# Group normalisation, eight-head self-attention and output projection with residual, per image

A Trainium2 kernel in raw Bass, and a series of changes to it. Each change is traced through the code, then its result is given.

A prologue scales each weight tile, splits it into two F16 parts, transposes the parts through PSUM into `wT`, normalises the first image and projects its first head pair. Each batch then runs four head pairs of 32 steps. In a step the tensor engine issues scores and value matmuls, the scalar engine takes exponentials into `phi` and `p32`, the pool subtracts them into `plo`, and the vector engine evacuates and splits. Projections for the next pair, output transposes and the previous image's output projection are interleaved into the same steps. The engines run from separate queues and are ordered by counting semaphores whose targets `at(k, c)` equal k times the batch index plus c; `yb` is the same buffer as `xs`.

## The inputs

The reference program's inputs, by name, type and shape:

~~~text
x: float32 [16, 512, 32, 32]
L0_conv_w_qkv: float32 [1536, 512]
L0_conv_b_qkv: float32 [1536]
L0_conv_w_proj: float32 [512, 512]
L0_conv_b_proj: float32 [512]
L0_conv_gamma: float32 [512]
L0_conv_beta: float32 [512]
~~~

## The kernel

This version passes the check below.

~~~python
import math
from contextlib import ExitStack
import concourse.bass as bass
from concourse import mybir
F32 = mybir.dt.float32
F32R = mybir.dt.float32r
F16 = mybir.dt.float16
BF16 = mybir.dt.bfloat16
ALU = mybir.AluOpType
ACT = mybir.ActivationFunctionType
AX = mybir.AxisListType
P = 128
BANK = 512
HEADS = 8
GROUPS = 32
EPS = 1e-6
W_UNIT = 256.0
X_UNIT = 32.0
V_UNIT = 1.0 / 256.0
P_UNIT = 16.0
def groupnorm_attention(
    nc: bass.Bass,
    x: bass.AP,
    w_qkv: bass.AP,
    b_qkv: bass.AP,
    w_proj: bass.AP,
    b_proj: bass.AP,
    gamma: bass.AP,
    beta: bass.AP,
    out: bass.AP,
):
    BATCH, C, HI, WI = x.shape
    N = HI * WI
    D = C // HEADS
    CT = C // P
    NT = N // P
    HALVES = N // BANK
    GSIZE = C // GROUPS
    PAIRS = HEADS // 2
    HSTEPS = HALVES * NT
    PSTEPS = 2 * HSTEPS
    STEPS = HEADS * HSTEPS
    WT = 4 * CT
    assert D * 2 == P and CT == PAIRS == 4 and HALVES == 2 and NT == 8
    x_d = x.rearrange("b (t p) h w -> b t p (h w)", p=P)
    out_d = out.rearrange("b (t p) h w -> b t p (h w)", p=P)
    wqkv_d = w_qkv.rearrange("(t p) c -> t p c", p=P)
    wproj_d = w_proj.rearrange("(t p) c -> t p c", p=P)
    with ExitStack() as ctx:
        def sb(name, shape, dt):
            return ctx.enter_context(nc.sbuf_tensor(name, shape, dt))
        def sem(name):
            return ctx.enter_context(nc.semaphore(name))
        xin = sb("xin", [P, CT, N], F32)
        xres = sb("xres", [P, CT, N], F32)
        xs = sb("xs", [P, 2, N], F32)
        xh = sb("xh", [P, 2, CT, N], F16)
        wT = sb("wT", [P, 2, CT, WT * P], F16)
        K1, K2, Q1, Q2 = range(4)
        qk = sb("qk", [P, 2, 2, 4, N], F32R)
        qk32 = sb("qk32", [P, 2, BANK], F32)
        VW = 2 * D + 1
        vb = sb("vb", [P, 2, NT, 2, VW], F16)
        RING = 4
        p32 = sb("p32", [P, RING, BANK], F32)
        phi = sb("phi", [P, RING, BANK], F16)
        plo = sb("plo", [P, RING, BANK], F16)
        on = sb("on", [P, 2, NT, P], F32)
        oT = sb("oT", [P, 2, CT, N], F16)
        yb = xs
        mx2 = sb("mx2", [P, NT, 2], F32)
        nmx = sb("nmx", [P, NT], F32)
        mxp = sb("mxp", [P, 2 * NT], BF16)
        rec = sb("rec", [P, 4], F32)
        bnst = sb("bnst", [P, CT, 2, 6], F32)
        mv = sb("mv", [P, CT, 2], F32)
        gn = sb("gn", [P, 10, CT], F32)
        GMEAN, DEV, SQ, VARC, VAR, RS0, RS1, RS2, RS3, RSTD = range(10)
        n2 = sb("n2", [P, WT], F32)
        bsum = sb("bsum", [P, WT], F32)
        bias = sb("bias", [P, WT], F32)
        bload = sb("bload", [P, WT], F32)
        fsc = sb("fsc", [P, WT], F32)
        rsc = sb("rsc", [P, WT], F32)
        osc = sb("osc", [P, WT], F32)
        vsc = sb("vsc", [P, CT], F32)
        ident32 = sb("ident32", [P, P], F32)
        ident16 = sb("ident16", [P, P], F16)
        identb = sb("identb", [P, P], BF16)
        ones32 = sb("ones32", [P, P], F32)
        gmat = sb("gmat", [P, P], F32)
        mask = sb("mask", [P, NT], F32)
        carrier = sb("carrier", [P, 1], F32)
        halfs = sb("halfs", [P, CT], F32)
        w_nat = xres[:, :, C:2 * C]
        gamma_r, beta_r, vnorm_r, vbias_r = (xres[:, i, 0:C] for i in range(4))
        w_scaled = xs[:, :, C:2 * C]
        diag = on[:, 0, :, :]
        def bank(name):
            return ctx.enter_context(nc.psum_tensor(name, [P, BANK], F32))
        S = [bank("S0"), bank("S1")]
        M = [bank("M0"), bank("M1")]
        O = [bank("O0"), bank("O1")]
        G = [bank("G0"), bank("G1")]
        scrap, scrap2 = O[0][:, 0:C], O[1][:, 0:C]
        s_const = sem("s_const")
        s_made = sem("s_made")
        s_row = sem("s_row")
        s_w = [sem(f"s_w{i}") for i in range(4)]
        s_wg, s_n2, s_f, s_wsc, s_whi, s_wlo, s_wtr, s_wtev_hi, s_wtev_lo = (
            sem(n) for n in ("s_wg", "s_n2", "s_f", "s_wsc", "s_whi", "s_wlo", "s_wtr", "s_wtev_hi", "s_wtev_lo"))
        s_fold = sem("s_fold")
        s_diag, s_rows, s_rowcp = sem("s_diag"), sem("s_rows"), sem("s_rowcp")
        x_loaded = [sem(f"x_loaded{i}") for i in range(CT)]
        res_copied = sem("res_copied")
        bn_done, stats_done, mean_mm, dev_done, var_mm, var_read = (
            sem(n) for n in ("bn_done", "stats_done", "mean_mm", "dev_done", "var_mm", "var_read"))
        gn_link, powered, s_pow = sem("gn_link"), sem("powered"), sem("s_pow")
        xs_done, xhi_done, xh_ready = sem("xs_done"), sem("xhi_done"), sem("xh_ready")
        qk_mm, qk_evac, k_hi, qk_split, q_lo = (
            sem(n) for n in ("qk_mm", "qk_evac", "k_hi", "qk_split", "q_lo"))
        v_mm, v_hi, v_ready = sem("v_mm"), sem("v_hi"), sem("v_ready")
        max_mm, reduced, mx_neg, mx_hi, mx_cast, mx_tr, mx_ready = (
            sem(n) for n in ("max_mm", "reduced", "mx_neg", "mx_hi", "mx_cast", "mx_tr", "mx_ready"))
        scores_mm, exp_done, plo_done, pv_mm = (
            sem(n) for n in ("scores_mm", "exp_done", "plo_done", "pv_mm"))
        o_rec, o_evac = sem("o_rec"), sem("o_evac")
        ot_mm, ot_hi, ot_ready = sem("ot_mm"), sem("ot_hi"), sem("ot_ready")
        y_mm, y_evac = sem("y_mm"), sem("y_evac")
        y_stored = [sem("y_stored0"), sem("y_stored1")]
        TILE_ORDER = [*range(2 * CT, 3 * CT), *range(2 * CT), *range(3 * CT, 4 * CT)]
        def counts(eng, b):
            kept = {}
            def at(k, c):
                if isinstance(b, int):
                    return k * b + c
                if k not in kept:
                    kept[k] = eng.snap(b * k)
                return kept[k] + c
            return at
        def wait(eng, semaphore, count):
            if isinstance(count, int) and count <= 0:
                return
            eng.wait_ge(semaphore, count)
        QK_STEPS = 3
        OT_AT = 4 * QK_STEPS
        V_AT = OT_AT + HALVES
        Y_AT = V_AT + NT
        MX_TR_AT = NT + 1
        block = ctx.enter_context(nc.Block())
        @block.sync
        def _(sp):
            sp.dma_start(gamma_r, gamma.rearrange("(a c) -> a c", a=1).broadcast_to([P, C])).then_inc(s_row, 16)
            sp.dma_start(beta_r, beta.rearrange("(a c) -> a c", a=1).broadcast_to([P, C])).then_inc(s_row, 16)
            sp.dma_start(bload[:, 0:3 * CT], b_qkv.rearrange("(t p) -> p t", p=P),
                         allow_slow_non_contiguous=True).then_inc(s_row, 16)
            sp.dma_start(bload[:, 3 * CT:WT], b_proj.rearrange("(t p) -> p t", p=P),
                         allow_slow_non_contiguous=True).then_inc(s_row, 16)
            def load_w(i):
                t = TILE_ORDER[i]
                if i >= 4:
                    sp.wait_ge(s_wg, 2 * (i - 4) + 2)
                src = wqkv_d[t] if t < 3 * CT else wproj_d[t - 3 * CT]
                sp.dma_start(w_nat[:, i % 4, :], src).then_inc(s_w[i % 4], 16)
            for i in range(4):
                load_w(i)
            for t in range(CT):
                sp.dma_start(xin[:, t, :], x_d[0, t]).then_inc(x_loaded[t], 16)
            for i in range(4, WT):
                load_w(i)
            def store(at, last_b):
                for t in range(CT):
                    wait(sp, y_evac, at(2 * CT, -2 * CT + 2 * t + 2))
                    sp.dma_start(out_d[last_b, t], yb[:, t % 2, :]).then_inc(y_stored[t % 2], 16)
            def batch(b, first=False, last=False):
                at = counts(sp, b)
                if not first:
                    store(at, b - 1)
                if not last:
                    for t in range(CT):
                        wait(sp, res_copied, at(CT, t + 1))
                        sp.dma_start(xin[:, t, :], x_d[b + 1, t]).then_inc(x_loaded[t], 16)
            batch(0, first=True)
            with sp.Fori(1, BATCH - 1) as b:
                batch(b)
            batch(BATCH - 1, last=True)
            store(counts(sp, BATCH), BATCH - 1)
            for i in range(2):
                sp.wait_ge(y_stored[i], 16 * BATCH * CT // 2)
        @block.tensor
        def _(pe):
            def mean_matmul(at, n):
                wait(pe, stats_done, at(1, n + 1))
                nc.tensor.matmul(M[1][:, 0:CT], gmat[:, :], mv[:, :, 0], start=True, stop=True).then_inc(mean_mm, 1)
            def var_matmul(at, n):
                wait(pe, dev_done, at(1, n + 1))
                nc.tensor.matmul(M[1][:, 0:CT], gmat[:, :], gn[:, VARC, :], start=True, stop=True).then_inc(var_mm, 1)
            def project_qk(at, pair, group, part, parts=QK_STEPS):
                col = (pair % PAIRS + PAIRS * (group // 2)) * P
                half = group % 2
                todo = [(k, w, h) for k in range(CT) for w, h in ((0, 0), (0, 1), (1, 0))]
                n = len(todo) // parts
                for i in range(part * n, part * n + n):
                    k, w, h = todo[i]
                    mm = nc.tensor.matmul(G[half][:, :], wT[:, w, k, col:col + P],
                                          xh[:, h, k, half * BANK:(half + 1) * BANK],
                                          start=(i == 0), stop=(i == len(todo) - 1))
                if part == parts - 1:
                    mm.then_inc(qk_mm, 1)
            def project_v(at, pair, mt):
                col = (2 * PAIRS + pair % PAIRS) * P
                dst = G[mt // 4][:, (mt % 4) * P:(mt % 4 + 1) * P]
                todo = [(k, w, h) for k in range(CT) for h, w in ((0, 0), (0, 1), (1, 0))]
                for i, (k, w, h) in enumerate(todo):
                    mm = nc.tensor.matmul(dst, xh[:, h, k, mt * P:(mt + 1) * P], wT[:, w, k, col:col + P],
                                          start=(i == 0), stop=(i == len(todo) - 1))
                if mt % 4 == 3:
                    mm.then_inc(v_mm, 1)
            def max_tiles(at, head, t):
                par, hd = head // 2 % 2, head % 2
                for half in range(HALVES):
                    wait(pe, reduced, at(STEPS, HSTEPS * head + 2 * t + half - 1))
                    nc.tensor.matmul(M[half][:, :], qk[:, par, hd, Q1, t * P:(t + 1) * P],
                                     qk[:, par, hd, K1, half * BANK:(half + 1) * BANK],
                                     start=True, stop=True).then_inc(max_mm, 1)
            def max_transpose(at, head):
                row = 0 if head % 2 else D
                wait(pe, mx_cast, at(HEADS, head + 1))
                dst = M[0][row:row + 2 * NT, 0:P // 2].bitcast(BF16)
                nc.tensor.transpose(dst, mxp[:, :], identb[:, :]).then_inc(mx_tr, 1)
            def scores(at, s):
                head, u = s // HSTEPS, s % HSTEPS
                par, hd, half, mt = head // 2 % 2, head % 2, u // NT, u % NT
                wait(pe, exp_done, at(STEPS, s - 1))
                if u == 0:
                    wait(pe, mx_ready, at(HEADS, head + 1))
                q, k = slice(half * BANK, (half + 1) * BANK), slice(mt * P, (mt + 1) * P)
                nc.tensor.matmul(S[s % 2][:, :], qk[:, par, hd, K1, k], qk[:, par, hd, Q1, q], start=True, stop=False)
                nc.tensor.matmul(S[s % 2][:, :], qk[:, par, hd, K2, k], qk[:, par, hd, Q2, q],
                                 start=False, stop=True).then_inc(scores_mm, 1)
            def values(at, s):
                head, u = s // HSTEPS, s % HSTEPS
                par, hd, half, mt = head // 2 % 2, head % 2, u // NT, u % NT
                if mt == 0:
                    wait(pe, o_evac, at(2 * HEADS, 2 * head + half - 1))
                wait(pe, plo_done, at(STEPS, s + 1))
                for j in range(4):
                    cols = slice(j * P, (j + 1) * P)
                    o = O[half][:, j * (D + 1):(j + 1) * (D + 1)]
                    hi = phi[:, s % RING, cols]
                    nc.tensor.matmul(o, hi, vb[:, par, mt, hd, 0:D + 1],
                                     start=(mt == 0 and j == 0), stop=False, skip_group_check=True)
                    nc.tensor.matmul(o[:, 0:D], hi, vb[:, par, mt, hd, D + 1:VW],
                                     start=False, stop=False, skip_group_check=True)
                    mm = nc.tensor.matmul(o, plo[:, s % RING, cols], vb[:, par, mt, hd, 0:D + 1],
                                          start=False, stop=(mt == NT - 1), skip_group_check=True)
                mm.then_inc(pv_mm, 1)
            def transpose_outputs(at, pair, half):
                wait(pe, o_evac, at(2 * HEADS, 4 * pair + 4))
                for j in range(4):
                    mm = nc.tensor.transpose(G[half][:, j * P:(j + 1) * P], on[:, pair % 2, 4 * half + j, :],
                                             ident32[:, :])
                mm.then_inc(ot_mm, 1)
            def project_out(i):
                t, half = i // 2, i % 2
                col = (3 * CT + t) * P
                todo = [(k, w, h) for k in range(CT) for w, h in ((0, 0), (0, 1), (1, 0))]
                for j, (k, w, h) in enumerate(todo):
                    mm = nc.tensor.matmul(G[half][:, :], wT[:, w, k, col:col + P],
                                          oT[:, h, k, half * BANK:(half + 1) * BANK],
                                          start=(j == 0), stop=(j == len(todo) - 1))
                mm.then_inc(y_mm, 1)
            pe.wait_ge(s_const, 1)
            for i in range(WT):
                if i == CT:
                    pe.wait_ge(s_diag, 1)
                    for j in range(2 * CT):
                        mm = nc.tensor.matmul(M[j // CT][:, (j % CT) * P:(j % CT + 1) * P], ones32[:, :],
                                              diag[:, j, :], start=True, stop=True)
                    mm.then_inc(s_rows, 1)
                pe.wait_ge(s_wlo, i + 1)
                if i >= 2:
                    pe.wait_ge(s_wtev_hi, i - 1)
                    pe.wait_ge(s_wtev_lo, i - 1)
                for dst, src in ((S[i % 2], phi), (G[i % 2], plo)):
                    for k in range(CT):
                        mm = nc.tensor.transpose(dst[:, 0:C // 2].bitcast(F16)[:, k * P:(k + 1) * P], src[:, i % RING, k * P:(k + 1) * P],
                                                 ident16[:, :])
                mm.then_inc(s_wtr, 1)
            at = counts(pe, 0)
            mean_matmul(at, 0)
            var_matmul(at, 0)
            pe.wait_ge(s_wtev_hi, WT)
            pe.wait_ge(s_wtev_lo, WT)
            pe.wait_ge(xh_ready, CT)
            for group in range(4):
                wait(pe, qk_evac, group - 1)
                project_qk(at, 0, group, 0, parts=1)
            for mt in range(NT):
                if mt % 4 == 0:
                    pe.wait_ge(qk_evac, 3 + mt // 4)
                project_v(at, 0, mt)
            pe.wait_ge(qk_split, 4)
            pe.wait_ge(q_lo, 2)
            pe.wait_ge(var_read, 1)
            for t in range(NT):
                max_tiles(at, 0, t)
            max_transpose(at, 0)
            scores(at, 0)
            scores(at, 1)
            def batch(b, first=False, last=False):
                at = counts(pe, b)
                for p in range(PAIRS):
                    has_next = not (last and p == PAIRS - 1)
                    has_prev = not (first and p == 0)
                    for t in range(PSTEPS):
                        s = PSTEPS * p + t
                        head, u = s // HSTEPS, s % HSTEPS
                        more = has_next or head < HEADS - 1
                        if s + 2 < STEPS or not last:
                            scores(at, s + 2)
                        if t == 0:
                            wait(pe, v_ready, at(2 * PAIRS, 2 * p + 2))
                        if u == 0 and more:
                            if (head + 1) % 2 == 0:
                                wait(pe, qk_split, at(4 * PAIRS, 4 * (p + 1) + 4))
                                wait(pe, q_lo, at(2 * PAIRS, 2 * (p + 1) + 2))
                            if p == 2 and t == HSTEPS and not last:
                                wait(pe, var_read, at(1, 2))
                        if u < NT and more:
                            max_tiles(at, head + 1, u)
                        if u == MX_TR_AT and more:
                            max_transpose(at, head + 1)
                        if t < OT_AT and has_next:
                            group, part = t // QK_STEPS, t % QK_STEPS
                            if part == 0:
                                if group >= 2:
                                    wait(pe, qk_evac, at(4 * PAIRS, 4 * (p + 1) + group - 1))
                                elif p == 1 and not first:
                                    wait(pe, y_evac, at(2 * CT, -1 + group))
                                else:
                                    wait(pe, v_ready, at(2 * PAIRS, 2 * p + group + 1))
                                if group == 0 and p == PAIRS - 1:
                                    wait(pe, xh_ready, at(CT, 2 * CT))
                            project_qk(at, p + 1, group, part)
                        if OT_AT <= t < V_AT and has_prev:
                            half = t - OT_AT
                            if has_next:
                                wait(pe, qk_evac, at(4 * PAIRS, 4 * (p + 1) + 3 + half))
                            else:
                                wait(pe, v_ready, at(2 * PAIRS, 2 * p + half + 1))
                            transpose_outputs(at, p - 1, half)
                        if V_AT <= t < Y_AT and has_next:
                            mt = t - V_AT
                            if mt % 4 == 0:
                                if has_prev:
                                    wait(pe, ot_ready, at(2 * PAIRS, 2 * (p - 1) + mt // 4 + 1))
                                else:
                                    wait(pe, qk_evac, at(4 * PAIRS, 4 * (p + 1) + 3 + mt // 4))
                            project_v(at, p + 1, mt)
                        if Y_AT <= t < Y_AT + 2 * CT and p == 0 and not first:
                            i = t - Y_AT
                            if i < 2:
                                wait(pe, v_ready, at(2 * PAIRS, 2 + i + 1))
                            else:
                                wait(pe, y_evac, at(2 * CT, -2 * CT + i - 1))
                            if i < 2:
                                wait(pe, ot_ready, at(2 * PAIRS, 0))
                            project_out(i)
                        if p == 2 and t == NT + 2 and not last:
                            wait(pe, reduced, at(STEPS, HSTEPS * (head + 1) + HSTEPS))
                            mean_matmul(at, 1)
                        if p == 2 and t == NT + 5 and not last:
                            var_matmul(at, 1)
                        values(at, s)
            batch(0, first=True)
            with pe.Fori(1, BATCH - 1) as b:
                batch(b)
            batch(BATCH - 1, last=True)
            at = counts(pe, BATCH)
            for half in range(HALVES):
                pe.wait_ge(ot_ready, 2 * PAIRS * BATCH - 4 + half + 1)
                transpose_outputs(at, -1, half)
            for i in range(2 * CT):
                if i < 2:
                    pe.wait_ge(ot_ready, 2 * PAIRS * BATCH)
                else:
                    pe.wait_ge(y_evac, 2 * CT * (BATCH - 1) + i - 1)
                project_out(i)
        @block.scalar
        def _(act):
            def evac_qk(at, pair, group):
                t = pair % PAIRS + PAIRS * (group // 2)
                n = 4 * pair + group
                wait(act, qk_mm, at(4 * PAIRS, n + 1))
                wait(act, qk_split, at(4 * PAIRS, n - 1))
                wait(act, q_lo, at(2 * PAIRS, 2 * pair + max(0, group - 1)))
                nc.scalar.activation(qk32[:, group % 2, :], G[group % 2][:, :], ACT.Identity,
                                     bias=bias[:, t:t + 1], scale=osc[:, t:t + 1]).then_inc(qk_evac, 1)
            def evac_v(at, pair, i):
                wait(act, v_mm, at(2 * PAIRS, 2 * pair + i + 1))
                wait(act, pv_mm, at(STEPS, PSTEPS * (pair - 1)))
                dst = vb[:, pair % 2, 4 * i:4 * i + 4, :, 0:D]
                src = G[i][:, :].rearrange("p (m h d) -> p m h d", m=4, h=2)
                nc.scalar.mul(dst, src, V_UNIT).then_inc(v_hi, 1)
            def evac_ot(at, pair, half):
                wait(act, ot_mm, at(2 * PAIRS, 2 * pair + half + 1))
                if pair == 0:
                    wait(act, y_mm, at(2 * CT, 0))
                nc.scalar.copy(oT[:, 0, pair % PAIRS, half * BANK:(half + 1) * BANK], G[half][:, :]).then_inc(ot_hi, 1)
            for i in range(WT):
                t = TILE_ORDER[i]
                act.wait_ge(s_wg, 2 * i + 1)
                if i >= 1:
                    act.wait_ge(s_n2, i)
                nc.scalar.activation(scrap2, xs[:, i % 2, 0:C], ACT.Square, accum_out=n2[:, t:t + 1]).then_inc(s_n2, 1)
                act.wait_ge(s_f, i + 1)
                if i >= 2:
                    act.wait_ge(s_wlo, i - 1)
                nc.scalar.activation(w_scaled[:, i % 2, :], xs[:, i % 2, 0:C], ACT.Copy,
                                     scale=fsc[:, t:t + 1]).then_inc(s_wsc, 1)
                act.wait_ge(s_wsc, i + 1)
                if i >= RING:
                    act.wait_ge(s_wtr, i - RING + 1)
                nc.scalar.copy(phi[:, i % RING, :], w_scaled[:, i % 2, :]).then_inc(s_whi, 1)
                act.wait_ge(s_wtr, i + 1)
                src = S[i % 2][:, 0:C // 2].bitcast(F16).rearrange("p (k n) -> p k n", k=CT)
                nc.scalar.copy(wT[:, 0, :, t * P:(t + 1) * P], src).then_inc(s_wtev_hi, 1)
            at = counts(act, 0)
            for group in range(4):
                evac_qk(at, 0, group)
            evac_v(at, 0, 0)
            evac_v(at, 0, 1)
            def batch(b, first=False, last=False):
                at = counts(act, b)
                for p in range(PAIRS):
                    has_next = not (last and p == PAIRS - 1)
                    has_prev = not (first and p == 0)
                    for t in range(PSTEPS):
                        s = PSTEPS * p + t
                        wait(act, scores_mm, at(STEPS, s + 1))
                        wait(act, pv_mm, at(STEPS, s + 1 - RING))
                        for dst in (phi, p32):
                            e = nc.scalar.activation(dst[:, s % RING, :], S[s % 2][:, :], ACT.Exp,
                                                     bias=math.log(P_UNIT), scale=float(D) ** -0.5)
                        e.then_inc(exp_done, 1)
                        f = t - 2
                        if 0 <= f < OT_AT and f % QK_STEPS == QK_STEPS - 1 and has_next:
                            evac_qk(at, p + 1, f // QK_STEPS)
                        if OT_AT <= f < V_AT and has_prev:
                            evac_ot(at, p - 1, f - OT_AT)
                        if f in (V_AT + 3, V_AT + 7) and has_next:
                            evac_v(at, p + 1, (f - V_AT) // 4)
            batch(0, first=True)
            with act.Fori(1, BATCH - 1) as b:
                batch(b)
            batch(BATCH - 1, last=True)
            at = counts(act, BATCH)
            evac_ot(at, -1, 0)
            evac_ot(at, -1, 1)
        @block.vector
        def _(dve):
            fold = [0]
            def link(ins):
                fold[0] += 1
                ins.then_inc(s_fold, 1)
                dve.wait_ge(s_fold, fold[0])
            LINKS = 8
            def group_stats(at, n):
                for t in range(CT):
                    wait(dve, x_loaded[t], at(16, 16 * n + 16))
                    for half in range(2):
                        last = nc.vector.bn_stats(bnst[:, t, half, :], xin[:, t, half * BANK:(half + 1) * BANK])
                last.then_inc(bn_done, 1)
                wait(dve, bn_done, at(1, n + 1))
                nc.vector.memset(carrier[:, :], 0.0)
                for t in range(CT):
                    last = nc.vector.bn_aggr(mv[:, t, :], bnst[:, t, :, :].rearrange("p a b -> p (a b)"))
                last.then_inc(stats_done, 1)
            def gn_wait(at, n, i):
                wait(dve, gn_link, at(LINKS, LINKS * n + i))
            def group_deviation(at, n):
                wait(dve, mean_mm, at(1, n + 1))
                nc.vector.tensor_copy(gn[:, GMEAN, :], M[1][:, 0:CT]).then_inc(gn_link, 1)
                gn_wait(at, n, 1)
                nc.vector.tensor_tensor(gn[:, DEV, :], mv[:, :, 0], gn[:, GMEAN, :], ALU.subtract).then_inc(gn_link, 1)
                gn_wait(at, n, 2)
                nc.vector.tensor_tensor(gn[:, SQ, :], gn[:, DEV, :], gn[:, DEV, :], ALU.mult).then_inc(gn_link, 1)
                gn_wait(at, n, 3)
                nc.vector.tensor_tensor(gn[:, VARC, :], gn[:, SQ, :], mv[:, :, 1], ALU.add).then_inc(dev_done, 1)
            def group_rstd(at, n):
                wait(dve, var_mm, at(1, n + 1))
                nc.vector.tensor_scalar(gn[:, VAR, :], M[1][:, 0:CT], EPS, None, ALU.add).then_inc(var_read, 1)
                wait(dve, var_read, at(1, n + 1))
                wait(dve, powered, at(1, n + 1))
                nc.vector.tensor_tensor(gn[:, RS1, :], gn[:, RS0, :], gn[:, RS0, :], ALU.mult).then_inc(gn_link, 1)
                gn_wait(at, n, 4)
                nc.vector.tensor_tensor(gn[:, RS2, :], gn[:, RS1, :], gn[:, VAR, :], ALU.mult).then_inc(gn_link, 1)
                gn_wait(at, n, 5)
                nc.vector.tensor_scalar(gn[:, RS3, :], gn[:, RS2, :], -0.5 * X_UNIT, 1.5 * X_UNIT,
                                        ALU.mult, ALU.add).then_inc(gn_link, 1)
                gn_wait(at, n, 6)
                nc.vector.tensor_tensor(gn[:, RSTD, :], gn[:, RS0, :], gn[:, RS3, :], ALU.mult).then_inc(gn_link, 1)
                gn_wait(at, n, 7)
                nc.vector.tensor_copy(gn[:, SQ, :], gn[:, RSTD, :]).then_inc(gn_link, 1)
                gn_wait(at, n, 8)
            def normalise(at, n, t):
                if t < 2:
                    wait(dve, y_stored[t], at(32, 32 * (n - 1)))
                wait(dve, xh_ready, at(CT, CT * n + t - 1))
                nc.vector.tensor_scalar(xs[:, t % 2, :], xin[:, t, :], gn[:, GMEAN, t:t + 1], gn[:, RSTD, t:t + 1],
                                        ALU.subtract, ALU.mult).then_inc(xs_done, 1)
                wait(dve, xs_done, at(CT, CT * n + t + 1))
                nc.vector.tensor_copy(xh[:, 0, t, :], xs[:, t % 2, :]).then_inc(xhi_done, 1)
                wait(dve, xhi_done, at(CT, CT * n + t + 1))
                nc.vector.tensor_tensor(xh[:, 1, t, :], xs[:, t % 2, :], xh[:, 0, t, :], ALU.subtract).then_inc(xh_ready, 1)
            def split_qk(at, pair, group):
                par, half = pair % 2, group % 2
                cols = slice(half * BANK, (half + 1) * BANK)
                n = 4 * pair + group
                wait(dve, qk_evac, at(4 * PAIRS, n + 1))
                wait(dve, scores_mm, at(STEPS, PSTEPS * (pair - 1)))
                a, b = qk32[0:D, half, :], qk32[D:P, half, :]
                if group < 2:
                    nc.vector.tensor_copy(qk[0:D, par, 0, Q1, cols], a)
                    nc.vector.tensor_copy(qk[D:P, par, 0, Q1, cols], a)
                    nc.vector.tensor_copy(qk[0:D, par, 1, Q1, cols], b)
                    nc.vector.tensor_copy(qk[D:P, par, 1, Q1, cols], b).then_inc(qk_split, 1)
                else:
                    nc.vector.tensor_copy(qk[0:D, par, 0, K1, cols], a)
                    nc.vector.tensor_copy(qk[0:D, par, 0, K2, cols], a)
                    nc.vector.tensor_copy(qk[D:P, par, 1, K1, cols], b)
                    nc.vector.tensor_copy(qk[D:P, par, 1, K2, cols], b).then_inc(k_hi, 1)
                    wait(dve, k_hi, at(2 * PAIRS, 2 * pair + half + 1))
                    nc.vector.tensor_tensor(qk[D:P, par, 0, K1, cols], a, qk[0:D, par, 0, K1, cols].bitcast(F32),
                                            ALU.subtract)
                    nc.vector.tensor_tensor(qk[0:D, par, 1, K1, cols], b, qk[D:P, par, 1, K1, cols].bitcast(F32),
                                            ALU.subtract).then_inc(qk_split, 1)
            def split_v(at, pair, i):
                wait(dve, v_hi, at(2 * PAIRS, 2 * pair + i + 1))
                v = vb[:, pair % 2, 4 * i:4 * i + 4, :, :].rearrange("p m h c -> p (m h) c")
                src = G[i][:, :].rearrange("p (m d) -> p m d", d=D)
                nc.vector.scalar_tensor_tensor(out=v[:, :, D + 1:VW], in0=src, scalar=V_UNIT, in1=v[:, :, 0:D],
                                               op0=ALU.mult, op1=ALU.subtract).then_inc(v_ready, 1)
            def split_ot(at, pair, half):
                cols = slice(half * BANK, (half + 1) * BANK)
                wait(dve, ot_hi, at(2 * PAIRS, 2 * pair + half + 1))
                nc.vector.tensor_tensor(oT[:, 1, pair % PAIRS, cols], G[half][:, :], oT[:, 0, pair % PAIRS, cols],
                                        ALU.subtract).then_inc(ot_ready, 1)
            def reduce_tiles(at, head, t):
                if t == 0:
                    wait(dve, mx_neg, at(HEADS, head))
                for half in range(HALVES):
                    wait(dve, max_mm, at(STEPS, HSTEPS * head + 2 * t + half + 1))
                    nc.vector.reduce_max(mx2[:, t, half:half + 1], M[half][:, :], AX.X).then_inc(reduced, 1)
            def cast_maxima(at, head):
                wait(dve, reduced, at(STEPS, HSTEPS * head + HSTEPS))
                wait(dve, mx_tr, at(HEADS, head))
                nc.vector.tensor_reduce(nmx[:, :], mx2[:, :, :], AX.X, ALU.max, negate=True).then_inc(mx_neg, 1)
                wait(dve, mx_neg, at(HEADS, head + 1))
                nc.vector.tensor_copy(mxp[:, 0:NT], nmx[:, :]).then_inc(mx_hi, 1)
                wait(dve, mx_hi, at(HEADS, head + 1))
                nc.vector.tensor_tensor(mxp[:, NT:2 * NT], nmx[:, :], mxp[:, 0:NT], ALU.subtract).then_inc(mx_cast, 1)
            def place_maxima(at, head):
                par, hd = head // 2 % 2, head % 2
                row = 0 if hd else D
                wait(dve, mx_tr, at(HEADS, head + 1))
                src = M[0][row:row + 2 * NT, 0:P // 2].bitcast(BF16).unsqueeze(1).broadcast_to([2 * NT, NT, P])
                dst = qk[row:row + 2 * NT, par, hd, Q2, :].rearrange("p (t n) -> p t n", n=P)
                nc.vector.tensor_tensor(dst, src, mask[row:row + 2 * NT, :].unsqueeze(2).broadcast_to([2 * NT, NT, P]), ALU.mult).then_inc(mx_ready, 1)
            def outputs(at, head, half):
                par, hd = head // 2 % 2, head % 2
                n = 2 * head + half
                o = O[half][:, 0:4 * (D + 1)].rearrange("p (j c) -> p j c", c=D + 1)
                wait(dve, pv_mm, at(STEPS, NT * (n + 1)))
                wait(dve, o_evac, at(2 * HEADS, n))
                nc.vector.reciprocal(rec[:, :], o[:, :, D]).then_inc(o_rec, 1)
                wait(dve, o_rec, at(2 * HEADS, n + 1))
                wait(dve, ot_mm, at(2 * PAIRS, 2 * (head // 2 - 1)))
                nc.vector.tensor_tensor(on[:, par, 4 * half:4 * half + 4, hd * D:(hd + 1) * D], o[:, :, 0:D],
                                        rec[:, :].unsqueeze(2).broadcast_to([P, 4, D]), ALU.mult).then_inc(o_evac, 1)
            def finish(at, i, ends=False):
                t, half = i // 2, i % 2
                cols = slice(half * BANK, (half + 1) * BANK)
                wait(dve, y_mm, at(2 * CT, -2 * CT + i + 1))
                if i == 0:
                    wait(dve, xh_ready, at(CT, 0))
                if t >= 2 or ends:
                    wait(dve, y_stored[t % 2], at(32, -16 if t >= 2 else -32))
                nc.vector.scalar_tensor_tensor(out=yb[:, t % 2, cols], in0=G[half][:, :],
                                               scalar=osc[:, 3 * CT + t:3 * CT + t + 1], in1=xres[:, t, cols],
                                               op0=ALU.mult, op1=ALU.add).then_inc(y_evac, 1)
            def keep_residual(at, t):
                wait(dve, y_evac, at(2 * CT, 0))
                nc.vector.tensor_scalar(xres[:, t, :], xin[:, t, :], bias[:, 3 * CT + t:3 * CT + t + 1], None,
                                        ALU.add).then_inc(res_copied, 1)
            dve.wait_ge(s_row, 64)
            for i in range(WT):
                t = TILE_ORDER[i]
                row, brow = (gamma_r, beta_r) if t < 3 * CT else (vnorm_r, vbias_r)
                dve.wait_ge(s_w[i % 4], 16 * (i // 4 + 1))
                if i >= 2:
                    dve.wait_ge(s_wsc, i - 1)
                if i == 3 * CT:
                    dve.wait_ge(s_rowcp, 1)
                nc.vector.tensor_tensor(xs[:, i % 2, 0:C], w_nat[:, i % 4, :], row, ALU.mult).then_inc(s_wg, 1)
                dve.wait_ge(s_wg, 2 * i + 1)
                nc.vector.tensor_tensor_reduce(out=scrap, in0=w_nat[:, i % 4, :], in1=brow, scale=1.0, scalar=0.0,
                                               op0=ALU.mult, op1=ALU.add, accum_out=bsum[:, t:t + 1]).then_inc(s_wg, 1)
                dve.wait_ge(s_wg, 2 * i + 2)
                link(nc.vector.tensor_tensor(bias[:, t:t + 1], bsum[:, t:t + 1], bload[:, t:t + 1], ALU.add))
                dve.wait_ge(s_pow, i + 1)
                nc.vector.tensor_scalar(fsc[:, t:t + 1], rsc[:, t:t + 1], 1e15, W_UNIT, ALU.min, ALU.mult).then_inc(s_f, 1)
                dve.wait_ge(s_f, i + 1)
                link(nc.vector.reciprocal(rsc[:, t:t + 1], fsc[:, t:t + 1]))
                link(nc.vector.tensor_scalar(osc[:, t:t + 1], rsc[:, t:t + 1], 1.0 / X_UNIT, None, ALU.mult))
                if 2 * CT <= t < 3 * CT:
                    link(nc.vector.tensor_scalar(vsc[:, t - 2 * CT:t - 2 * CT + 1], rsc[:, t:t + 1],
                                                 W_UNIT, None, ALU.mult))
                if i == CT - 1:
                    dve.wait_ge(s_const, 1)
                    for j in range(2 * CT):
                        col = vsc[:, j:j + 1] if j < CT else bias[:, CT + j:CT + j + 1]
                        last = nc.vector.tensor_scalar(diag[:, j, :], ident32[:, :], col, None, ALU.mult)
                    last.then_inc(s_diag, 1)
                if i == CT:
                    dve.wait_ge(s_rows, 1)
                    nc.vector.tensor_copy(vnorm_r, M[0][:, :])
                    nc.vector.tensor_copy(vbias_r, M[1][:, :]).then_inc(s_rowcp, 1)
                dve.wait_ge(s_whi, i + 1)
                if i >= RING:
                    dve.wait_ge(s_wtr, i - RING + 1)
                nc.vector.tensor_tensor(plo[:, i % RING, :], w_scaled[:, i % 2, :], phi[:, i % RING, :],
                                        ALU.subtract).then_inc(s_wlo, 1)
                dve.wait_ge(s_wtr, i + 1)
                src = G[i % 2][:, 0:C // 2].bitcast(F16).rearrange("p (k n) -> p k n", k=CT)
                nc.vector.tensor_copy(wT[:, 1, :, t * P:(t + 1) * P], src).then_inc(s_wtev_lo, 1)
            at = counts(dve, 0)
            group_stats(at, 0)
            group_deviation(at, 0)
            group_rstd(at, 0)
            dve.wait_ge(s_wlo, WT)
            dve.wait_ge(s_wsc, WT)
            for t in range(CT):
                normalise(at, 0, t)
            for group in range(4):
                split_qk(at, 0, group)
            split_v(at, 0, 0)
            split_v(at, 0, 1)
            for t in range(NT):
                reduce_tiles(at, 0, t)
            cast_maxima(at, 0)
            place_maxima(at, 0)
            def batch(b, first=False, last=False):
                at = counts(dve, b)
                for p in range(PAIRS):
                    has_next = not (last and p == PAIRS - 1)
                    has_prev = not (first and p == 0)
                    for t in range(PSTEPS):
                        s = PSTEPS * p + t
                        head, u = s // HSTEPS, s % HSTEPS
                        more = has_next or head < HEADS - 1
                        if s % NT == 0 and (s > 0 or not first):
                            outputs(at, (s // NT - 1) // 2, (s // NT - 1) % 2)
                        if u < NT and more:
                            reduce_tiles(at, head + 1, u)
                        if u == NT and more:
                            cast_maxima(at, head + 1)
                        if u == NT + 1 and more:
                            place_maxima(at, head + 1)
                        f = t - 2
                        if 0 <= f < OT_AT and f % QK_STEPS == QK_STEPS - 1 and has_next:
                            split_qk(at, p + 1, f // QK_STEPS)
                        if OT_AT <= f < V_AT and has_prev:
                            split_ot(at, p - 1, f - OT_AT)
                        if f in (V_AT + 3, V_AT + 7) and has_next:
                            split_v(at, p + 1, (f - V_AT) // 4)
                        if Y_AT <= t - 1 < Y_AT + 2 * CT and p == 0 and not first:
                            finish(at, t - 1 - Y_AT)
                        if p == 1 and NT + 2 <= t < NT + 2 + CT:
                            keep_residual(at, t - NT - 2)
                        if not last:
                            if p == 1 and t == PSTEPS - NT:
                                group_stats(at, 1)
                            if p == 2 and t == NT + 3:
                                group_deviation(at, 1)
                            if p == 2 and t == NT + 6:
                                group_rstd(at, 1)
                            if p == 2 and t in (Y_AT + 1, Y_AT + 3, Y_AT + 5, Y_AT + 7):
                                if t == Y_AT + 1:
                                    wait(dve, v_mm, at(2 * PAIRS, 2 * PAIRS))
                                normalise(at, 1, (t - Y_AT - 1) // 2)
            batch(0, first=True)
            with dve.Fori(1, BATCH - 1) as b:
                batch(b)
            batch(BATCH - 1, last=True)
            at = counts(dve, BATCH)
            outputs(at, -1, 1)
            split_ot(at, -1, 0)
            split_ot(at, -1, 1)
            for i in range(2 * CT):
                finish(at, i, ends=True)
        @block.gpsimd
        def _(pool):
            made = [0]
            def then(ins):
                made[0] += 1
                ins.then_inc(s_made, 1)
                pool.wait_ge(s_made, made[0])
            def constant(tile, value):
                then(nc.gpsimd.memset(tile, value))
            def select(tile, op, fill, base, pattern, mult):
                then(nc.gpsimd.affine_select(out=tile, in_=tile, compare_op=op, fill=fill, base=base,
                                             pattern=pattern, channel_multiplier=mult))
            for ident in (ident32, ident16, identb):
                constant(ident[:, :], 0.0)
                select(ident[:, :], ALU.not_equal, 1.0, 0, [[-1, P]], 1)
            constant(ones32[:, :], 1.0)
            constant(gmat[:, :], 1.0 / GSIZE)
            gm = gmat[:, :].rearrange("p (g e) -> p g e", e=GSIZE)
            select(gm, ALU.is_ge, 0.0, 0, [[-GSIZE, P // GSIZE], [0, GSIZE]], 1)
            select(gm, ALU.is_ge, 0.0, GSIZE - 1, [[GSIZE, P // GSIZE], [0, GSIZE]], -1)
            constant(mask[:, :], 0.0)
            for first_row in (0, NT, D, D + NT):
                select(mask[:, :], ALU.not_equal, 1.0, -first_row, [[-1, NT]], 1)
            for par in range(2):
                for hd, rows in ((0, slice(D, P)), (1, slice(0, D))):
                    constant(qk[rows, par, hd, K2, :].bitcast(F32), 1.0)
                    constant(qk[rows, par, hd, Q2, :].bitcast(F32), 0.0)
            constant(vb[:, :, :, :, D:D + 1], 1.0)
            nc.gpsimd.memset(halfs[:, :], -0.5).then_inc(s_const, 1)
            pool.wait_ge(s_const, 1)
            def split_q(at, pair, group):
                par, cols = pair % 2, slice(group * BANK, (group + 1) * BANK)
                wait(pool, qk_split, at(4 * PAIRS, 4 * pair + group + 1))
                nc.gpsimd.tensor_tensor(qk[0:D, par, 0, Q2, cols], qk32[0:D, group, :],
                                        qk[0:D, par, 0, Q1, cols].bitcast(F32), ALU.subtract)
                nc.gpsimd.tensor_tensor(qk[D:P, par, 1, Q2, cols], qk32[D:P, group, :],
                                        qk[D:P, par, 1, Q1, cols].bitcast(F32), ALU.subtract).then_inc(q_lo, 1)
            for i in range(WT):
                t = TILE_ORDER[i]
                pool.wait_ge(s_n2, i + 1)
                nc.gpsimd.tensor_tensor(rsc[:, t:t + 1], n2[:, t:t + 1], halfs[:, 0:1], ALU.pow).then_inc(s_pow, 1)
            def power(at, n):
                wait(pool, var_read, at(1, n + 1))
                nc.gpsimd.tensor_tensor(gn[:, RS0, :], gn[:, VAR, :], halfs[:, :], ALU.pow).then_inc(powered, 1)
            at = counts(pool, 0)
            power(at, 0)
            split_q(at, 0, 0)
            split_q(at, 0, 1)
            pool.wait_ge(q_lo, 2)
            def batch(b, first=False, last=False):
                at = counts(pool, b)
                for p in range(PAIRS):
                    has_next = not (last and p == PAIRS - 1)
                    for t in range(PSTEPS):
                        s = PSTEPS * p + t
                        wait(pool, exp_done, at(STEPS, s + 1))
                        nc.gpsimd.tensor_tensor(plo[:, s % RING, :], p32[:, s % RING, :], phi[:, s % RING, :],
                                                ALU.subtract).then_inc(plo_done, 1)
                        f = t - 2
                        if p == 2 and t == NT + 6 and not last:
                            power(at, 1)
                        if has_next and f in (QK_STEPS - 1, 2 * QK_STEPS - 1):
                            wait(pool, plo_done, at(STEPS, s + 1))
                            split_q(at, p + 1, f // QK_STEPS)
                            wait(pool, q_lo, at(2 * PAIRS, 2 * (p + 1) + f // QK_STEPS + 1))
            batch(0, first=True)
            with pool.Fori(1, BATCH - 1) as b:
                batch(b)
            batch(BATCH - 1, last=True)
_INS = ["x", "L0_conv_w_qkv", "L0_conv_b_qkv", "L0_conv_w_proj", "L0_conv_b_proj", "L0_conv_gamma", "L0_conv_beta"]
def kernel(**inputs):
    import numpy as _np
    import concourse.bacc as _bacc
    from concourse import mybir as _mybir
    from concourse.bass_utils import run_bass_kernel_spmd as _run
    nc = _bacc.Bacc("TRN2", target_bir_lowering=False, num_devices=1)
    arrays, args = {}, []
    for name in _INS:
        a = _np.ascontiguousarray(inputs[name])
        arrays[f"in_{name}_dram"] = a
        args.append(nc.dram_tensor(f"in_{name}_dram", a.shape, _mybir.dt.from_np(a.dtype), kind="ExternalInput").ap())
    shape = _np.asarray(inputs["x"]).shape
    args.append(nc.dram_tensor("out_0_dram", shape, _mybir.dt.float32, kind="ExternalOutput").ap())
    groupnorm_attention(nc, *args)
    r = _run(nc, [arrays], core_ids=[0])
    return r.results[0]["out_0_dram"]
~~~

## The check

Each version is built for the chip and then run in the instruction-level simulator with its race detector on. The run must end, and the outputs must be finite and agree with the reference within bounds. A version can fail by a data race (a PSUM bank conflict among them), a semaphore race, a deadlock, NaN or inf, wrong values, a read of memory that it has not written, or a refusal by the build. The simulator fills memory that was never written with NaN and refuses most reads of bytes that still belong to an earlier tile.

## Change 1, to the kernel above

~~~diff
--- before.py
+++ after.py
@@ -90,7 +90,6 @@
         ones32 = sb("ones32", [P, P], F32)
         gmat = sb("gmat", [P, P], F32)
         mask = sb("mask", [P, NT], F32)
-        carrier = sb("carrier", [P, 1], F32)
         halfs = sb("halfs", [P, CT], F32)
         w_nat = xres[:, :, C:2 * C]
         gamma_r, beta_r, vnorm_r, vbias_r = (xres[:, i, 0:C] for i in range(4))
@@ -394,7 +393,10 @@
                 n = 4 * pair + group
                 wait(act, qk_mm, at(4 * PAIRS, n + 1))
                 wait(act, qk_split, at(4 * PAIRS, n - 1))
-                wait(act, q_lo, at(2 * PAIRS, 2 * pair + max(0, group - 1)))
+                if group < 2:
+                    wait(act, q_lo, at(2 * PAIRS, 2 * pair - (0 if group == 0 else 0)))
+                else:
+                    wait(act, q_lo, at(2 * PAIRS, 2 * pair + group - 1))
                 nc.scalar.activation(qk32[:, group % 2, :], G[group % 2][:, :], ACT.Identity,
                                      bias=bias[:, t:t + 1], scale=osc[:, t:t + 1]).then_inc(qk_evac, 1)
             def evac_v(at, pair, i):
@@ -473,7 +475,6 @@
                         last = nc.vector.bn_stats(bnst[:, t, half, :], xin[:, t, half * BANK:(half + 1) * BANK])
                 last.then_inc(bn_done, 1)
                 wait(dve, bn_done, at(1, n + 1))
-                nc.vector.memset(carrier[:, :], 0.0)
                 for t in range(CT):
                     last = nc.vector.bn_aggr(mv[:, t, :], bnst[:, t, :, :].rearrange("p a b -> p (a b)"))
                 last.then_inc(stats_done, 1)
@@ -579,14 +580,13 @@
                 wait(dve, ot_mm, at(2 * PAIRS, 2 * (head // 2 - 1)))
                 nc.vector.tensor_tensor(on[:, par, 4 * half:4 * half + 4, hd * D:(hd + 1) * D], o[:, :, 0:D],
                                         rec[:, :].unsqueeze(2).broadcast_to([P, 4, D]), ALU.mult).then_inc(o_evac, 1)
-            def finish(at, i, ends=False):
+            def finish(at, i):
                 t, half = i // 2, i % 2
                 cols = slice(half * BANK, (half + 1) * BANK)
                 wait(dve, y_mm, at(2 * CT, -2 * CT + i + 1))
                 if i == 0:
                     wait(dve, xh_ready, at(CT, 0))
-                if t >= 2 or ends:
-                    wait(dve, y_stored[t % 2], at(32, -16 if t >= 2 else -32))
+                wait(dve, y_stored[t % 2], at(32, -32 + 16 * (t // 2)))
                 nc.vector.scalar_tensor_tensor(out=yb[:, t % 2, cols], in0=G[half][:, :],
                                                scalar=osc[:, 3 * CT + t:3 * CT + t + 1], in1=xres[:, t, cols],
                                                op0=ALU.mult, op1=ALU.add).then_inc(y_evac, 1)
@@ -699,7 +699,7 @@
             split_ot(at, -1, 0)
             split_ot(at, -1, 1)
             for i in range(2 * CT):
-                finish(at, i, ends=True)
+                finish(at, i)
         @block.gpsimd
         def _(pool):
             made = [0]
@@ -748,7 +748,6 @@
             power(at, 0)
             split_q(at, 0, 0)
             split_q(at, 0, 1)
-            pool.wait_ge(q_lo, 2)
             def batch(b, first=False, last=False):
                 at = counts(pool, b)
                 for p in range(PAIRS):
~~~

The change removes `carrier` and its memset, rewrites the `q_lo` wait in `evac_qk` as two branches, makes `finish` wait on `y_stored` for every `t`, and drops `pool.wait_ge(q_lo, 2)`. Two things are to be checked: whether every `y_stored` count in `finish` is reachable and covers earlier stores of `yb`, and whether each access to `Q2` and `qk32` stays ordered after the prologue's `split_q` calls.

`store` issues two DMAs per output from each slot of `yb`, and each adds 16 to that slot's `y_stored`. At batch count b the wait for `t` of 0 or 1 is 32b - 32, every store of earlier outputs. SP issues the last of them in its batch b - 1, once `y_evac` reaches 8(b - 1) from that batch's eight `finish` calls. For `t` of 2 or 3 it is 32b - 16, adding tile `t - 2` of the same output, whose `finish` calls come first. All counts are reachable and complete.

The prologue's `split_q` calls read `qk32` and write `Q2` of parity 0. PE passes `pe.wait_ge(q_lo, 2)` before any `scores`. The two branches in `evac_qk` still yield 2·pair for groups 0 and 1, then 2·pair + 1 and 2·pair + 2, so each `qk32` half is overwritten after its reader. `place_maxima` for head 0 writes rows 64 to 79, disjoint from rows 0 to 63. The pool's next `split_q` uses parity 1 and is followed by a wait for `q_lo` of 3, before parity 0 returns. `bn_done` still precedes `bn_aggr`.

Verdict: it passes the check.

Result: the version passed the check.

## Change 2, to the kernel above

~~~diff
--- before.py
+++ after.py
@@ -579,14 +579,13 @@
                 wait(dve, ot_mm, at(2 * PAIRS, 2 * (head // 2 - 1)))
                 nc.vector.tensor_tensor(on[:, par, 4 * half:4 * half + 4, hd * D:(hd + 1) * D], o[:, :, 0:D],
                                         rec[:, :].unsqueeze(2).broadcast_to([P, 4, D]), ALU.mult).then_inc(o_evac, 1)
-            def finish(at, i, ends=False):
+            def finish(at, i):
                 t, half = i // 2, i % 2
                 cols = slice(half * BANK, (half + 1) * BANK)
                 wait(dve, y_mm, at(2 * CT, -2 * CT + i + 1))
                 if i == 0:
                     wait(dve, xh_ready, at(CT, 0))
-                if t >= 2 or ends:
-                    wait(dve, y_stored[t % 2], at(32, -16 if t >= 2 else -32))
+                wait(dve, y_stored[t % 2], at(32, -32 + 16 * (t // 2)))
                 nc.vector.scalar_tensor_tensor(out=yb[:, t % 2, cols], in0=G[half][:, :],
                                                scalar=osc[:, 3 * CT + t:3 * CT + t + 1], in1=xres[:, t, cols],
                                                op0=ALU.mult, op1=ALU.add).then_inc(y_evac, 1)
@@ -699,7 +698,7 @@
             split_ot(at, -1, 0)
             split_ot(at, -1, 1)
             for i in range(2 * CT):
-                finish(at, i, ends=True)
+                finish(at, i)
         @block.gpsimd
         def _(pool):
             made = [0]
~~~

The change drops the `ends` parameter of `finish` and replaces its conditional `y_stored` wait by one that every call makes, with a count computed from `t`. Two things are to be checked: whether the count for `t` of 2 or 3 covers the store of the tile that last used that `yb` slot, and whether the count for `t` of 0 or 1 is reachable in every batch.

Tile `t` is stored from `yb[:, t % 2, :]`, so slot 0 serves tiles 0 and 2, slot 1 tiles 1 and 3, and each store adds 16 to `y_stored[t % 2]`. At batch count b the earlier outputs have contributed 32b - 32. For `t` of 2 or 3 the new count is 32b - 32 + 16, which also includes tile `t - 2` of the same output, the slot's last user. That store waits for `y_evac` from the earlier `finish` calls. Tile `t`'s own store cannot inflate the count, because it waits for the `y_evac` of this call.

For `t` of 0 or 1 the count is 32b - 32. `finish` is skipped in the first batch, so the smallest value is 0 at b = 1. In general SP issues the last of the needed stores in its batch b - 1, released by `y_evac` of 8(b - 1), which the eight `finish` calls of that batch supply. The final calls use b = BATCH and ask 32·BATCH - 32, fed the same way. Each count is reached with no help from the call that waits.

Verdict: it passes the check.

Result: the version passed the check.

## Change 3, to the kernel above

~~~diff
--- before.py
+++ after.py
@@ -424,8 +424,8 @@
                     act.wait_ge(s_wtr, i - RING + 1)
                 nc.scalar.copy(phi[:, i % RING, :], w_scaled[:, i % 2, :]).then_inc(s_whi, 1)
                 act.wait_ge(s_wtr, i + 1)
-                src = S[i % 2][:, 0:C // 2].bitcast(F16).rearrange("p (k n) -> p k n", k=CT)
-                nc.scalar.copy(wT[:, 0, :, t * P:(t + 1) * P], src).then_inc(s_wtev_hi, 1)
+                src = S[i % 2][:, :].bitcast(F16).rearrange("p (a k n) -> p a k n", a=2, k=CT)
+                nc.scalar.copy(wT[:, 0, :, t * P:(t + 1) * P], src[:, 0]).then_inc(s_wtev_hi, 1)
             at = counts(act, 0)
             for group in range(4):
                 evac_qk(at, 0, group)
~~~

The change has the scalar engine's `wT` copy view the whole of `S[i % 2]` as two F16 parts and read `src[:, 0]`, instead of slicing `S[i % 2]` before the bitcast. Two things are to be checked: whether `src[:, 0]` names exactly the columns that the `phi` transposes write, and whether its `k` and `n` dimensions match the order in which `wT[:, 0]` is filled.

`CT * P` makes C equal to 512, and a bank `S[i % 2]` has 512 F32 columns, so the bitcast gives 1024 F16 columns. With `a=2` and `k=CT`, n is 128, and `a` is the outermost factor: `src[:, 0]` is F16 columns 0 to 511. The `phi` transposes write `dst[:, 0:C // 2].bitcast(F16)[:, k * P:(k + 1) * P]`, that is 256 F32 columns seen as 512 F16 columns, filled by k of 0 to 3. The two sets are equal, and columns 512 to 1023 are not read. `act.wait_ge(s_wtr, i + 1)` orders the read after the transposes, and PE at iteration i + 2 waits for `s_wtev_hi` of i + 1 before rewriting the bank.

In `src[:, 0]`, element (k, n) lies at column 128k + n, where transpose k put its output. The destination `wT[:, 0, :, t * P:(t + 1) * P]` has dimensions 128, 4, 128, with k in the middle. Block k therefore lands in `wT[:, 0, k, ...]`, which `project_qk` pairs with `xh[:, h, k, ...]`.

Verdict: it passes the check.

Result: the version passed the check.

## Change 4, to the kernel above

~~~diff
--- before.py
+++ after.py
@@ -699,7 +699,7 @@
             split_ot(at, -1, 0)
             split_ot(at, -1, 1)
             for i in range(2 * CT):
-                finish(at, i, ends=True)
+                finish(at, i)
         @block.gpsimd
         def _(pool):
             made = [0]
~~~

The change calls `finish` after the last batch without `ends=True`, so those calls wait on `y_stored` only when `t` is 2 or 3. Two things are to be checked: whether the earlier stores from `yb` are ordered before the final `finish` calls for `t` of 0 and 1 by some other wait, and whether the wait for `t` of 2 and 3 covers the store that last read the slot.

`yb = xs`, and in its last batch SP issues four stores of output BATCH - 2: tiles 0 and 2 from slot 0, tiles 1 and 3 from slot 1. When they finish, each `y_stored` stands at 32(BATCH - 1). In that batch the vector engine waits on `y_stored[0]` only in `finish` for `t` of 2, with `at(32, -16)`, or 32(BATCH - 1) - 16. That covers tile 0's store but not tile 2's. The wait in `normalise` sits under `if not last:` and last asked for 32(BATCH - 2).

The final `finish(at, 0)` has `ends` false and `t` 0, so it waits for `y_mm` and `xh_ready`. PE and the vector engine raise those, and neither count depends on tile 2's store. The Trainium skill, DMA: Bandwidth & Descriptors, makes the full completion semaphore the evidence that a DMA is done. The write to slot 0 of `xs` is thus unordered against tile 2's store, one increment of 16 short. Slot 1 has the same fault, met later at `t` of 1.

For `t` of 2 or 3, 32·BATCH - 16 covers the final output's tile `t - 2`, so that place holds. The write for `t` of 0 is a data race.

Verdict: it fails with a data race.

Result: the version failed with a data race.

~~~text
RaceCondition: Single-core race (core 0)
WRITE(xs) without proper synchronization with prior op READ(xs) that updates y_stored0 to 480, but this WRITE only waited on y_stored0 >= 464. The prior op is SDMA packets on HWDGE queue of SP (qSPDynamicHW) engines 0,1,2,3,4,5,6,7,8,9,10,11,12,13,14,15 (#142 on engine 0).
Prior Instruction I-178 :  SP DMACopy wait:S[y_evac]>=118 out=[dt.float32@out_0_dram_set+7602176:[[1024, 128], [1, 1024]]] in=[dt.float32@xs_set:[[2048, 128], [1, 1024]]] queue=qSPDynamicHW mode=Copy oob_is_err=True cce_op=AluOpType.bypass single_packet=False ant_dge_precooked=True  update:S[y_stored0]+=16
[cut]
~~~

## Change 5, on top of change 1

~~~diff
--- before.py
+++ after.py
@@ -324,7 +324,7 @@
                             if (head + 1) % 2 == 0:
                                 wait(pe, qk_split, at(4 * PAIRS, 4 * (p + 1) + 4))
                                 wait(pe, q_lo, at(2 * PAIRS, 2 * (p + 1) + 2))
-                            if p == 2 and t == HSTEPS and not last:
+                            if p == 2 and t == HSTEPS:
                                 wait(pe, var_read, at(1, 2))
                         if u < NT and more:
                             max_tiles(at, head + 1, u)
@@ -748,6 +748,7 @@
             power(at, 0)
             split_q(at, 0, 0)
             split_q(at, 0, 1)
+            pool.wait_ge(q_lo, 2)
             def batch(b, first=False, last=False):
                 at = counts(pool, b)
                 for p in range(PAIRS):
~~~

The change makes the tensor engine wait on `var_read` at `p == 2`, `t == HSTEPS` in the last batch too, and restores `pool.wait_ge(q_lo, 2)`. Two things are to be checked: whether `var_read` is incremented often enough to reach `at(1, 2)` in every batch that waits for it, and whether the prologue's `split_q` calls raise `q_lo` to 2.

`var_read` is incremented in `group_rstd`, which runs once in the prologue and once per batch under `if not last:`. Over the whole kernel it reaches 1 + (BATCH - 1) = BATCH. The wait asks `at(1, 2)`, or b + 2. In a batch that is not the last, the prologue plus b + 1 calls supply b + 2. With b = BATCH - 1 the wait asks BATCH + 1, one more than all increments.

PE stops there at step 2 · 32 + 16 = 80, having issued `scores(at, s + 2)` for step 82, so `scores_mm` stops at `at(STEPS, 83)`. The scalar engine parks on `at(STEPS, 84)` before its next exponential, and the pool parks on `exp_done` at the same count. The vector engine parks in `reduce_tiles` for head 6, on `max_mm` of `at(STEPS, 97)`, whose matmuls stand behind PE's wait. No `group_rstd` lies ahead in this batch, so nothing releases PE and every engine stays parked.

In the prologue each of the two `split_q` calls adds 1 to `q_lo`, so `pool.wait_ge(q_lo, 2)` passes. The `var_read` wait alone deadlocks the kernel.

Verdict: it deadlocks.

Result: the version deadlocked.

~~~text
DeadlockException: Deadlock detected!
simulate(): machine quiescent with 29 timeline(s) still parked — deadlock:
  core 0 I-12248: parked on SemWait { wait: SyncWait { sync_type: semaphore, id: 152, ant_name: Some("scores_mm"), wait_mode: sem_ge_imm, wait_value: Some(2004), wait_reg: None }, receive_overhead_ns: 4 }
  core 0 I-15030: parked on SemWait { wait: SyncWait { sync_type: semaphore, id: 145, ant_name: Some("max_mm"), wait_mode: sem_ge_imm, wait_value: Some(2017), wait_reg: None }, receive_overhead_ns: 7 }
  core 0 I-15032: parked on DeviceAcquire { device: Engine { engine: DVE, component: WAIT_STAGE }, role: OTHER, parts: DeviceParts { mask: 65535, mode: 0 } }
  core 0 I-15034: parked on DeviceAcquire { device: Engine { engine: DVE, component: WAIT_STAGE }, role: OTHER, parts: DeviceParts { mask: 65535, mode: 0 } }
[cut]
~~~

## Change 6, to the kernel above

~~~diff
--- before.py
+++ after.py
@@ -585,8 +585,7 @@
                 wait(dve, y_mm, at(2 * CT, -2 * CT + i + 1))
                 if i == 0:
                     wait(dve, xh_ready, at(CT, 0))
-                if t >= 2 or ends:
-                    wait(dve, y_stored[t % 2], at(32, -16 if t >= 2 else -32))
+                wait(dve, y_stored[t % 2], at(32, -32 + 16 * (t // 2)))
                 nc.vector.scalar_tensor_tensor(out=yb[:, t % 2, cols], in0=G[half][:, :],
                                                scalar=osc[:, 3 * CT + t:3 * CT + t + 1], in1=xres[:, t, cols],
                                                op0=ALU.mult, op1=ALU.add).then_inc(y_evac, 1)
~~~

The change makes the `y_stored` wait in `finish` unconditional, with a count computed from `t // 2`, and keeps the `ends` parameter, which the body no longer reads. Two things are to be checked: whether the stores needed for each count can be issued before the `finish` call that waits for them, and whether each count covers the last store from `yb[:, t % 2]`.

`store` sends tile `t` after `y_evac` reaches `at(2 * CT, -2 * CT + 2 * t + 2)`, that is after both halves of tile `t`. For `t` of 0 or 1 at batch count b, the wait of 32b - 32 needs the stores of outputs up to b - 2. Their last `y_evac` target, 8(b - 1), is met by `finish` calls of the previous batch. For `t` of 2 or 3, 32b - 16 needs also tile `t - 2` of this output, whose two `finish` calls precede. SP first issues any loads of its batch b - 1, which need `res_copied` of up to 4b, supplied by `keep_residual` in the vector engine's batch b - 1.

Each slot takes two stores per output, 16 each. 32b - 32 ends with tile 2 or 3 of the previous output, and 32b - 16 ends with tile 0 or 1 of this one: in both cases the slot's last store. The Trainium skill, DMA: Bandwidth & Descriptors, warns that a later DMA in flight on the same semaphore can fill a count early. Here the slot's next store waits for this call's own `y_evac`, so each count equals everything issued and is met only when all of it is done.

Verdict: it passes the check.

Result: the version passed the check.

## Change 7, on top of change 1

~~~diff
--- before.py
+++ after.py
@@ -281,9 +281,10 @@
                 if i >= 2:
                     pe.wait_ge(s_wtev_hi, i - 1)
                     pe.wait_ge(s_wtev_lo, i - 1)
-                for dst, src in ((S[i % 2], phi), (G[i % 2], plo)):
+                dst = S[i % 2][:, :].bitcast(F16).rearrange("p (a k n) -> p a k n", a=2, k=CT)
+                for part, src in ((0, phi), (1, plo)):
                     for k in range(CT):
-                        mm = nc.tensor.transpose(dst[:, 0:C // 2].bitcast(F16)[:, k * P:(k + 1) * P], src[:, i % RING, k * P:(k + 1) * P],
+                        mm = nc.tensor.transpose(dst[:, part, k, :], src[:, i % RING, k * P:(k + 1) * P],
                                                  ident16[:, :])
                 mm.then_inc(s_wtr, 1)
             at = counts(pe, 0)
@@ -748,6 +749,7 @@
             power(at, 0)
             split_q(at, 0, 0)
             split_q(at, 0, 1)
+            pool.wait_ge(q_lo, 2)
             def batch(b, first=False, last=False):
                 at = counts(pool, b)
                 for p in range(PAIRS):
~~~

The change has the tensor engine write the weight transposes of both `phi` and `plo` into two parts of `S[i % 2]`, and restores `pool.wait_ge(q_lo, 2)`. Two things are to be checked: whether the scalar and vector copies into `wT` read the locations that these transposes write, and whether both engines' evacuations of `S[i % 2]` are ordered against its other accesses.

A bank's 512 F32 columns become 1024 F16 columns under the bitcast, so part 0 is columns 0 to 511 of `S[i % 2]` and part 1 is columns 512 to 1023. The scalar copy reads `S[i % 2][:, 0:C // 2]`, which is part 0, where the `phi` transposes now land. The vector copy still takes `src = G[i % 2][:, 0:C // 2].bitcast(F16)`, while the `plo` transposes land in part 1 of `S[i % 2]`.

At i = 0 the vector engine passes `dve.wait_ge(s_wtr, i + 1)` and reads `G[0]`. The writers of `G` are `project_qk`, `project_v`, `transpose_outputs` and `project_out`, all issued after the weight loop and after `pe.wait_ge(s_wtev_lo, WT)`, which this very copy must help to satisfy. The read therefore comes before the bank's first write. A chip would load whatever the bank held into `wT[:, 1]`.

The accesses to `S[i % 2]` are ordered: the scalar copy waits for `s_wtr`, and PE rewrites the bank after `s_wtev_hi` of i - 1. The pool's wait is met by two `split_q` increments. The first vector copy reads an unwritten bank.

Verdict: it reads memory that it has not written, or goes out of bounds.

Result: the version read memory that it had not written, or went out of bounds.

~~~text
RuntimeError: Attempt to read data for psum tensor G0 (id: 7) accessed memory that's uninitialized
~~~
